# Order-check result moved to another PSUM bank, with its flag computed earlier and awaited by GpSimd, in a gather/segment-max graph layer with residual LayerNorm

A Trainium2 kernel in raw Bass, reviewed for correctness before it was run.

## The reference

~~~python
import numpy as np
import jax
import jax.numpy as jnp
def _softmax(x, axis=-1):
    return jax.nn.softmax(x, axis=axis)
def _gelu(x):
    return jax.nn.gelu(x, approximate=True)
def _silu(x):
    return jax.nn.silu(x)
def _sigmoid(x):
    return jax.nn.sigmoid(x)
def _layernorm(x, axis=-1, eps=1e-05):
    m = jnp.mean(x, axis=axis, keepdims=True)
    v = jnp.var(x, axis=axis, keepdims=True)
    return (x - m) / jnp.sqrt(v + eps)
def _scatter_add(tgt, idx, src, axis=0):
    return tgt.at[idx].add(src)
def _segment_sum(src, seg, n):
    return jax.ops.segment_sum(src, seg, n)
kernel_name = 'mk_gnn_resnorm_d1_gnn_r8_04a72b'
def setup_inputs(seed: int=0):
    np.random.seed(seed)
    _w = jnp.asarray
    def _rec_inputs():
        import jax
        import jax.numpy as jnp
        _gk = jax.random.key(seed)
        x = -0.0008691 + 1 * jax.random.normal(jax.random.fold_in(_gk, 1), (6250, 128), jnp.float32)
        _s = jax.random.randint(jax.random.fold_in(_gk, 2), (100000,), 0, 6250, jnp.int32)
        _d = jax.random.randint(jax.random.fold_in(_gk, 3), (100000,), 0, 6250, jnp.int32)
        _loop = jnp.arange(6250, dtype=jnp.int32)
        src = jnp.concatenate([_s, _d, _loop])
        dst = jnp.concatenate([_d, _s, _loop])
        _o = jnp.argsort(dst, stable=True)
        src = src[_o]
        dst = dst[_o]
        return (x, src, dst)
    x, src, dst = _rec_inputs()
    def _L0_gnn_setup():
        import jax, jax.numpy as jnp
        import numpy as np
        N_NODES = 1250
        N_EDGES = 80000
        IN_CH = 128
        OUT_CH = 128
        key = jax.random.key(seed)
        k1, k2, k3, k4 = jax.random.split(key, 4)
        x = jax.random.normal(k1, (N_NODES, IN_CH), dtype=jnp.float32)
        edge_index = jax.random.randint(k2, (2, N_EDGES), 0, N_NODES, dtype=jnp.int64)
        bound = 1.0 / np.sqrt(2 * IN_CH)
        W = jax.random.uniform(k3, (OUT_CH, 2 * IN_CH), dtype=jnp.float32, minval=-bound, maxval=bound)
        b = jax.random.uniform(k4, (OUT_CH,), dtype=jnp.float32, minval=-bound, maxval=bound)
        return {'x': x, 'W': W, 'b': b, 'edge_index': edge_index}
    _L0_gnn_all = _L0_gnn_setup()
    _L0_gnn_in = {k: v for k, v in _L0_gnn_all.items() if k in ('W', 'b')}
    del _L0_gnn_all
    return {'x': x, 'src': src, 'dst': dst, 'L0_gnn_W': _L0_gnn_in['W'], 'L0_gnn_b': _L0_gnn_in['b']}
def reference(x, src, dst, L0_gnn_W, L0_gnn_b):
    import jax
    import jax.numpy as jnp
    def _L0_gnn_ref(x, W, b, edge_index):
        import jax, jax.numpy as jnp
        import numpy as np
        N_NODES = 1250
        N_EDGES = 80000
        IN_CH = 128
        OUT_CH = 128
        src, dst = (edge_index[0], edge_index[1])
        x_i = x[dst]
        x_j = x[src]
        feat = jnp.concatenate([x_i, x_j - x_i], axis=-1)
        msg = feat @ W.T + b
        out = jax.ops.segment_max(msg, dst, num_segments=x.shape[0])
        return jnp.where(jnp.isfinite(out), out, 0.0)
    edge_index = jnp.stack([src, dst])
    x = _layernorm(x + _L0_gnn_ref(x, L0_gnn_W, L0_gnn_b, edge_index), axis=-1)
    return x
_drawn_inputs = setup_inputs
def setup_inputs(seed=0):
    import zlib
    import numpy as np
    out = dict(_drawn_inputs(seed))
    spreads = {}
    factors = {}
    for name, (base, spread) in spreads.items():
        noise = np.random.default_rng([zlib.crc32(name.encode()), seed]).standard_normal(out[name].shape)
        drawn = base * np.exp(spread * noise) if base else spread * noise
        out[name] = jnp.asarray(drawn.astype(out[name].dtype))
    for name, factor in factors.items():
        out[name] = (out[name] * factor).astype(out[name].dtype)
    return out
~~~

## The kernel before

This version failed with a data race:

~~~text
PsumBankConflict: PSUM bank conflict (core 0): PE WRITE(p_small) and the earlier DVE READ(p_small) both use PSUM bank 6, partitions 0-31, and nothing orders them: the earlier instruction is DVE instruction #2521 and engine PE is only synchronized with DVE instructions through #2520. Two engines may not access one 2048-byte PSUM bank within the same 32-partition quadrant at the same time, reads included and whether or not their bytes overlap (here partitions 0-127 on DVE and 0-0 on PE): the bank is one single-ported RAM per partition and the hardware does not arbitrate. On trn2 the NEFF runs to completion and NRT reports TRAINIUM_NC_ERROR_TYPE_PSUM_COLLISION (NRT_EXEC_COMPLETED_WITH_ERR, code 1004), a colliding read can return corrupted data and a colliding Activation or DVE write is mostly dropped; measured for every pairing of a PE write, an Activation read or write and a DVE read or write in one block, clean across quadrants and across banks. Order the two with a semaphore wait, or put them on different banks. (neuron-cc's scheduler fences such pairs, in a pass concourse does not run; Tile serializes the accesses to each PSUM bank.)
Prior Instruction I-2959 : DVE TensorCopy wait:S[s_pfull]>=1 out=[dt.float32@full_capT_set:[[128, 128], [1, 128]]] in=[dt.float32@p_small_set:[[512, 128], [1, 128]]]  update:S[s_dve]++1
[cut]
~~~

~~~python
from contextlib import ExitStack
import concourse.bass as bass
from concourse import mybir
P = 128
F32 = mybir.dt.float32
BF16 = mybir.dt.bfloat16
I32 = mybir.dt.int32
I16 = mybir.dt.int16
ALU = mybir.AluOpType
ACT = mybir.ActivationFunctionType
AX_X = mybir.AxisListType.X
F32_MAX = 3.4028234663852886e38
ROUND = 12582912.0
FAR = float(1 << 20)
EPS = 1e-5
def largest_divisor(n, most):
    return max(d for d in range(1, most + 1) if n % d == 0)
def build(nc, x, src, dst, W, b, out):
    N, D = x.shape
    E, = src.shape
    HI = largest_divisor(N, P - 1)
    LO = N // HI
    EDGE_COLS = -(-E // P)
    LAST_COLS = E - (P - 1) * EDGE_COLS
    U = largest_divisor(EDGE_COLS // 2, 16)
    GU = U - 1
    BLOCKS = EDGE_COLS // U
    PAIRS = BLOCKS // 2
    PICKED = BLOCKS - 2
    assert PAIRS * 2 * U == EDGE_COLS and 0 < LAST_COLS <= EDGE_COLS and D == P
    HISTORY_ROWS = P * EDGE_COLS
    LOWEST_ROW = HISTORY_ROWS
    SPARE_ROW = HISTORY_ROWS + 1
    GROUP = 4
    GROUPS = -(-LO // GROUP)
    CHUNK_GROUPS = [0, 2, 5, 8, 11, GROUPS]
    CHUNKS = len(CHUNK_GROUPS) - 1
    CHUNK_LO = [min(g * GROUP, LO) for g in CHUNK_GROUPS]
    HOTS = 5
    HOT_LO = LO // HOTS
    HALF = P // 2
    WARM_UP = 24
    TAIL = 4
    HI_SPLIT = [(0, HI // 16 * 16), (HI // 16 * 16, HI)]
    EDGE_SPLIT = [(0, 112), (112, P - 1)]
    EDGE_LOADS = 2 * len(EDGE_SPLIT) + 5
    table = nc.dram_tensor("table", [N, D], F32, kind="Internal").ap()
    history = nc.dram_tensor("history", [SPARE_ROW + P, D], F32, kind="Internal").ap()
    history_cols = history[0:HISTORY_ROWS, :].rearrange("(p k) d -> p (k d)", p=P)
    x_rows = x.rearrange("(h l) d -> h (l d)", l=LO)
    table_rows = table.rearrange("(h l) d -> h (l d)", l=LO)
    out_rows = out.rearrange("(h l) d -> h (l d)", l=LO)
    with ExitStack() as ctx:
        def sb(name, shape, dt=F32):
            return ctx.enter_context(nc.sbuf_tensor(name, shape, dt))
        def ps(name, shape):
            return ctx.enter_context(nc.psum_tensor(name, shape, F32))
        def sem(name):
            return ctx.enter_context(nc.semaphore(name))
        x_sb = sb("x_sb", [P, LO, D])
        parts01 = x_sb[:, :, :].rearrange("p l d -> p (l d)").bitcast(BF16).rearrange(
            "p (s l d) -> p s l d", s=2, d=D)
        part2 = sb("part2", [P, LO, D], BF16)
        parts = [parts01[:, 0], parts01[:, 1], part2[:, :, :]]
        xT = sb("xT", [P, LO, HI])
        M = sb("M", [P, LO, D])
        w_sb = sb("w_sb", [P, 2 * D])
        w_diff = sb("w_diff", [P, D])
        w2T = sb("w2T", [P, D])
        wdT = sb("wdT", [P, D])
        b_row = sb("b_row", [1, GROUP * D])
        one_row = sb("one_row", [1, P])
        lowest = sb("lowest", [1, D])
        ident = sb("ident", [P, P])
        before = sb("before", [P, P])
        digit_i = sb("digit_i", [P, P], I32)
        digit = sb("digit", [P, P], BF16)
        zeros = sb("zeros", [P, P], BF16)
        eps = sb("eps", [P, 1])
        node_i = sb("node_i", [P, LO], I32)
        node = sb("node", [P, LO, HALF], I16)
        src_sb = sb("src_sb", [P, EDGE_COLS], I32)
        dst_f = sb("dst_f", [P, EDGE_COLS + 2])
        dst_i = dst_f[:, :].bitcast(I32)
        change = sb("change", [P, EDGE_COLS + 1])
        work = sb("work", [P, EDGE_COLS])
        col_i = work[:, :].bitcast(I32)
        hi_bf = sb("hi_bf", [P, EDGE_COLS], BF16)
        lo_bf = sb("lo_bf", [P, EDGE_COLS], BF16)
        stage = [sb(f"stage{i}", [P, U], I32) for i in range(2)]
        rows = [sb(f"rows{i}", [P, U, D]) for i in range(2)]
        running = [sb(f"running{i}", [P, U, D]) for i in range(2)]
        hot_hi = [sb(f"hot_hi{i}", [P, U, HI], BF16) for i in range(2)]
        hot_lo = [sb(f"hot_lo{i}", [P, U, LO], BF16) for i in range(2)]
        src_wide = sb("src_wide", [P, P])
        src_row = [sb(f"src_row{i}", [P, P], I16) for i in range(2)]
        hot_src = sb("hot_src", [P, 2, LO, P], BF16)
        slow_B = M[:, :, :].rearrange("p l d -> p (l d)")[:, 0:N]
        slow_max = hot_src[:, :, :, :].rearrange("p s l e -> p (s l e)").bitcast(F32)[:, 0:N]
        SLOW_HI = [(h, min(h + 512 // LO, HI)) for h in range(0, HI, 512 // LO)]
        size = rows[0][:, 0:2 * GROUP, :].rearrange("p (s u) d -> p s (u d)", s=2)
        finite = rows[1][:, :, :].rearrange("p u d -> p (u d)").bitcast(I32)
        y = running[0][:, :, :].rearrange("p u d -> p (u d)")
        count = sb("count", [P, LO])
        upto = sb("upto", [P, LO])
        rowsum = sb("rowsum", [P, 1])
        offset = sb("offset", [P, 1])
        end_idx = sb("end_idx", [P, LO], I32)
        nonempty = sb("nonempty", [P, LO])
        ones_lo = sb("ones_lo", [P, LO])
        flags = sb("flags", [P, 2])
        caps = sb("caps", [P, 2])
        full_bc = sb("full_bc", [P, P])
        full_capT = sb("full_capT", [P, P])
        first_end = sb("first_end", [P, 1])
        has_end = sb("has_end", [P, 1])
        falls = sb("falls", [P, 1])
        ones_col = sb("ones_col", [P, 1])
        unsorted_i = sb("unsorted_i", [1, 1], I32)
        base_i = sb("base_i", [P, 2], I32)
        base_f = sb("base_f", [P, 2])
        fix_from = sb("fix_from", [P, 1])
        fix_to = sb("fix_to", [P, 1])
        fix_from_i = sb("fix_from_i", [P, 1], I32)
        fix_to_i = sb("fix_to_i", [P, 1], I32)
        fix_rows = sb("fix_rows", [P, D])
        fixed = sb("fixed", [P, D])
        carryT = sb("carryT", [P, P + 1])
        stats = sb("stats", [P, LO, 6])
        mean_var = sb("mean_var", [P, LO, 2])
        std = sb("std", [P, LO])
        rstd = sb("rstd", [P, LO])
        shift = sb("shift", [P, LO])
        p_xT = [ps(f"p_xT{i}", [P, 512]) for i in range(2)]
        p_picked = p_xT
        p_B = [ps(f"p_B{i}", [P, 512]) for i in range(2)]
        p_A = p_B
        p_w = ps("p_w", [P, 512])
        p_src = p_w
        p_count = ps("p_count", [P, 512])
        p_small = ps("p_small", [P, 512])
        p_carry = ps("p_carry", [P, 512])
        s_const = sem("s_const")
        s_x = [sem(f"s_x{c}") for c in range(CHUNKS)]
        s_x_again = [sem(f"s_x_again{c}") for c in range(CHUNKS)]
        s_w = sem("s_w")
        s_edges_clear = sem("s_edges_clear")
        s_edges = sem("s_edges")
        s_node_i = sem("s_node_i")
        s_node = sem("s_node")
        s_dst = sem("s_dst")
        s_change = sem("s_change")
        s_zeros = sem("s_zeros")
        s_wdiff = sem("s_wdiff")
        s_order = sem("s_order")
        s_porder = sem("s_porder")
        s_unsorted = sem("s_unsorted")
        s_slow_pB = sem("s_slow_pB")
        s_slow_B = sem("s_slow_B")
        s_slow_edges = sem("s_slow_edges")
        s_slow_turned = sem("s_slow_turned")
        s_slow_rows = sem("s_slow_rows")
        s_slow_out = sem("s_slow_out")
        s_pw = sem("s_pw")
        s_wT = sem("s_wT")
        s_pxT = sem("s_pxT")
        s_xT = sem("s_xT")
        s_pB = sem("s_pB")
        s_B = sem("s_B")
        s_part = [sem(f"s_part{i}") for i in range(3)]
        s_rest = [sem(f"s_rest{i}") for i in range(2)]
        s_pA = sem("s_pA")
        s_A = sem("s_A")
        s_table = [sem(f"s_table{c}") for c in range(CHUNKS)]
        s_dve = sem("s_dve")
        s_lowest = sem("s_lowest")
        s_lowest_out = sem("s_lowest_out")
        s_fullbc = sem("s_fullbc")
        s_pfull = sem("s_pfull")
        s_staged = sem("s_staged")
        s_go = sem("s_go")
        s_rows = [sem(f"s_rows{i}") for i in range(2)]
        s_rows_tail = [sem(f"s_rows_tail{i}") for i in range(-(-GU // TAIL))]
        s_steps = sem("s_steps")
        s_hot = sem("s_hot")
        s_counted = sem("s_counted")
        s_wide = sem("s_wide")
        s_psrc = sem("s_psrc")
        s_src_row = sem("s_src_row")
        s_hot_src = sem("s_hot_src")
        s_picked = sem("s_picked")
        s_history = [sem(f"s_history{i}") for i in range(2)]
        s_rowsum = sem("s_rowsum")
        s_poffset = sem("s_poffset")
        s_ends = sem("s_ends")
        s_fix_read = sem("s_fix_read")
        s_pT = sem("s_pT")
        s_carryT = sem("s_carryT")
        s_pcarry = sem("s_pcarry")
        s_fixed = sem("s_fixed")
        s_fix_written = sem("s_fix_written")
        s_max = [sem(f"s_max{g}") for g in range(GROUPS)]
        s_sum = sem("s_sum")
        s_y = sem("s_y")
        s_size = sem("s_size")
        s_finite = sem("s_finite")
        s_var = sem("s_var")
        s_std = sem("s_std")
        s_shift = sem("s_shift")
        s_normed = sem("s_normed")
        s_out = sem("s_out")
        block = ctx.enter_context(nc.Block())
        LAST = (BLOCKS - 1) % 2
        def group_lo(g):
            return g * GROUP, min((g + 1) * GROUP, LO)
        def chunk_of(g):
            return max(c for c in range(CHUNKS) if CHUNK_GROUPS[c] <= g)
        @block.sync
        def _(sp):
            sp.dma_start(w_sb[:, :], W).then_inc(s_w, 16)
            def load_x(c, done):
                for h0, h1 in HI_SPLIT:
                    sp.dma_start(x_sb[h0:h1, CHUNK_LO[c]:CHUNK_LO[c + 1], :],
                                 x_rows[h0:h1, CHUNK_LO[c] * D:CHUNK_LO[c + 1] * D]).then_inc(done, 16)
            for c in range(CHUNKS):
                load_x(c, s_x[c])
            sp.wait_ge(s_edges_clear, 3)
            dst_main = dst[0:(P - 1) * EDGE_COLS].rearrange("(p k) -> p k", k=EDGE_COLS)
            dst_next = dst[EDGE_COLS:EDGE_COLS * P - EDGE_COLS].rearrange("(p k) -> p k", k=EDGE_COLS)
            for p0, p1 in EDGE_SPLIT:
                sp.dma_start(dst_i[p0:p1, 1:EDGE_COLS + 1], dst_main[p0:p1, :]).then_inc(s_edges, 16)
            sp.dma_start(dst_i[P - 1:P, 1:LAST_COLS + 1],
                         dst[(P - 1) * EDGE_COLS:E].rearrange("(a k) -> a k", a=1)).then_inc(s_edges, 16)
            sp.dma_start(dst_i[1:P, 0:1], dst_main[0:P - 1, EDGE_COLS - 1:EDGE_COLS],
                         allow_slow_non_contiguous=True).then_inc(s_edges, 16)
            sp.dma_start(dst_i[0:P - 2, EDGE_COLS + 1:EDGE_COLS + 2], dst_next[:, 0:1],
                         allow_slow_non_contiguous=True).then_inc(s_edges, 16)
            sp.dma_start(dst_i[P - 2:P - 1, EDGE_COLS + 1:EDGE_COLS + 2],
                         dst[(P - 1) * EDGE_COLS:(P - 1) * EDGE_COLS + 1].rearrange("(a k) -> a k", a=1)
                         ).then_inc(s_edges, 16)
            src_main = src[0:(P - 1) * EDGE_COLS].rearrange("(p k) -> p k", k=EDGE_COLS)
            for p0, p1 in EDGE_SPLIT:
                sp.dma_start(src_sb[p0:p1, :], src_main[p0:p1, :]).then_inc(s_edges, 16)
            sp.dma_start(src_sb[P - 1:P, 0:LAST_COLS],
                         src[(P - 1) * EDGE_COLS:E].rearrange("(a k) -> a k", a=1)).then_inc(s_edges, 16)
            for c in range(CHUNKS):
                sp.wait_ge(s_B, CHUNK_GROUPS[c + 1])
                for h0, h1 in HI_SPLIT:
                    sp.dma_start(table_rows[h0:h1, CHUNK_LO[c] * D:CHUNK_LO[c + 1] * D],
                                 M[h0:h1, CHUNK_LO[c]:CHUNK_LO[c + 1], :]).then_inc(s_table[c], 16)
            for k in range(GROUP):
                sp.dma_start(b_row[0:1, k * D:(k + 1) * D], b.rearrange("(a d) -> a d", a=1)).then_inc(s_w, 16)
            sp.wait_ge(s_lowest, 1)
            sp.dma_start(history[LOWEST_ROW:LOWEST_ROW + 1, :], lowest[0:1, :]).then_inc(s_lowest_out, 16)
            def write_history(j, par, u0=0, u1=U):
                sp.wait_ge(s_steps, j * U + u1)
                sp.dma_start(history_cols[:, bass.ds(j * (U * D) + u0 * D, (u1 - u0) * D)],
                             running[par][:, u0:u1, :].rearrange("p u d -> p (u d)")
                             ).then_inc(s_history[par], 16)
            with sp.Fori(0, PAIRS - 1) as i:
                for par in range(2):
                    write_history(i * 2 + par, par)
            write_history(BLOCKS - 2, 0)
            write_history(BLOCKS - 1, 1, 0, 2 * TAIL)
            write_history(BLOCKS - 1, 1, 2 * TAIL, U)
            sp.wait_ge(s_picked, PICKED)
            sp.wait_ge(s_fix_read, 16)
            for c in range(CHUNKS):
                load_x(c, s_x_again[c])
            for g in range(GROUPS):
                l0, l1 = group_lo(g)
                sp.wait_ge(s_normed, l1)
                for h0, h1 in HI_SPLIT:
                    sp.dma_start(out_rows[h0:h1, l0 * D:l1 * D], M[h0:h1, l0:l1, :]).then_inc(s_out, 16)
            sp.wait_ge(s_out, 16 * len(HI_SPLIT) * GROUPS)
        @block.gpsimd
        def _(pool):
            pool.memset(ident[:, :], 0.0).then_inc(s_const, 1)
            pool.memset(before[:, :], 0.0).then_inc(s_const, 1)
            pool.memset(dst_i[:, LAST_COLS + 1:EDGE_COLS + 2], N).then_inc(s_edges_clear, 1)
            pool.memset(dst_i[:, 0:1], -1).then_inc(s_edges_clear, 1)
            pool.memset(src_sb[:, LAST_COLS:EDGE_COLS], 0).then_inc(s_edges_clear, 1)
            pool.wait_ge(s_const, 2)
            pool.affine_select(out=ident[:, :], in_=ident[:, :], compare_op=ALU.not_equal, fill=1.0,
                               base=0, pattern=[[-1, P]], channel_multiplier=1).then_inc(s_const, 1)
            pool.affine_select(out=before[:, :], in_=before[:, :], compare_op=ALU.is_ge, fill=1.0,
                               base=0, pattern=[[-1, P]], channel_multiplier=1).then_inc(s_const, 1)
            pool.iota(digit_i[:, :], pattern=[[1, P]], base=0, channel_multiplier=0).then_inc(s_const, 1)
            pool.iota(col_i, pattern=[[1, EDGE_COLS]], base=0, channel_multiplier=0).then_inc(s_const, 1)
            pool.iota(base_i[:, 0:1], pattern=[[0, 1]], base=0, channel_multiplier=EDGE_COLS).then_inc(s_const, 1)
            pool.iota(base_i[:, 1:2], pattern=[[0, 1]], base=SPARE_ROW, channel_multiplier=1
                      ).then_inc(s_const, 1)
            pool.iota(node_i[:, :], pattern=[[1, LO]], base=0, channel_multiplier=LO).then_inc(s_node_i, 1)
            pool.wait_ge(s_node_i, 1)
            pool.tensor_copy(node[:, :, :], node_i[:, :].unsqueeze(2).to_broadcast([P, LO, HALF])
                             ).then_inc(s_node, 1)
            pool.wait_ge(s_edges, 16 * EDGE_LOADS)
            pool.tensor_copy(dst_f[:, :], dst_i[:, :]).then_inc(s_dst, 1)
            for c in range(CHUNKS):
                pool.wait_ge(s_table[c], 16 * len(HI_SPLIT))
            def gather_row(par, u, landed):
                pool.indirect_dma_start(
                    out=rows[par][:, u, :], out_offset=None, in_=table[:, :],
                    in_offset=bass.IndirectOffsetOnAxis(ap=stage[par][:, u:u + 1], axis=0),
                ).then_inc(landed, 16)
            def clear_to_gather(j):
                pool.wait_ge(s_staged, j + 1)
                pool.wait_ge(s_steps, (j - 1) * U)
                pool.sem_inc(s_go, 1)
            for par in range(2):
                pool.wait_ge(s_staged, par + 1)
                for u in range(U):
                    gather_row(par, u, s_rows[par])
            with pool.Fori(1, PAIRS - 1) as i:
                for par in range(2):
                    clear_to_gather(i * 2 + par)
                    for u in range(GU):
                        gather_row(par, u, s_rows[par])
            clear_to_gather(BLOCKS - 2)
            for u in range(GU):
                gather_row(0, u, s_rows[0])
            clear_to_gather(BLOCKS - 1)
            for u in range(GU):
                gather_row(1, u, s_rows_tail[u // TAIL])
            for par in range(2):
                pool.wait_ge(s_history[par], 16 * (PAIRS + par))
            pool.wait_ge(s_lowest_out, 16)
            pool.indirect_dma_start(
                out=fix_rows[:, :], out_offset=None, in_=history[0:HISTORY_ROWS, :],
                in_offset=bass.IndirectOffsetOnAxis(ap=fix_from_i[:, 0:1], axis=0)).then_inc(s_fix_read, 16)
            pool.wait_ge(s_fixed, 1)
            pool.indirect_dma_start(
                out=history[:, :], out_offset=bass.IndirectOffsetOnAxis(ap=fix_to_i[:, 0:1], axis=0),
                in_=fixed[:, :], in_offset=None).then_inc(s_fix_written, 16)
            pool.wait_ge(s_fix_written, 16)
            pool.wait_ge(s_ends, 1)
            unsorted = pool.value_load(unsorted_i[0:1, 0:1], min_val=0, max_val=1)
            with pool.If(unsorted > 0):
                pool.wait_ge(s_slow_rows, GROUPS + 1)
                for h0, h1 in HI_SPLIT:
                    pool.dma_start(history[0:N, :].rearrange("(h l) d -> h (l d)", l=LO)[h0:h1, :],
                                   M[h0:h1, :, :].rearrange("p l d -> p (l d)")).then_inc(s_slow_out, 16)
                pool.wait_ge(s_slow_out, 16 * len(HI_SPLIT))
            for g in range(GROUPS):
                l0, l1 = group_lo(g)
                for l in range(l0, l1):
                    pool.indirect_dma_start(
                        out=M[:, l, :], out_offset=None, in_=history[0:LOWEST_ROW + 1, :],
                        in_offset=bass.IndirectOffsetOnAxis(ap=end_idx[:, l:l + 1], axis=0),
                    ).then_inc(s_max[g], 16)
        @block.scalar
        def _(act):
            for g in range(GROUPS):
                l0, l1 = group_lo(g)
                act.wait_ge(s_pB, g + 1)
                act.copy(M[0:HI, l0:l1, :].rearrange("p l d -> p (l d)"),
                         p_B[g % 2][0:HI, 0:(l1 - l0) * D]).then_inc(s_B, 1)
            def stage_block(j, i, par, first):
                if not first:
                    act.wait_ge(s_rows[par], (i - 1) * (16 * GU) + 16 * U)
                act.copy(stage[par][:, :], src_sb[:, bass.ds(j * U, U)]).then_inc(s_staged, 1)
            def src_to_row(q, par):
                if isinstance(q, int) and q == 0:
                    pass
                else:
                    act.wait_ge(s_psrc, q)
                act.copy(src_wide[:, :], src_sb[:, bass.ds(q * U + (2 * U + GU), 1)].to_broadcast([P, P])
                         ).then_inc(s_wide, 1)
                act.wait_ge(s_psrc, q + 1)
                if not (isinstance(q, int) and q < 2):
                    act.wait_ge(s_hot_src, (q - 1) * HOTS)
                act.copy(src_row[par][:, :], p_src[:, 0:P]).then_inc(s_src_row, 1)
            act.wait_ge(s_edges, 16 * EDGE_LOADS)
            for par in range(2):
                stage_block(par, 0, par, True)
            act.wait_ge(s_pxT, GROUPS)
            act.wait_ge(s_B, GROUPS)
            for n in range(3):
                for c in range(CHUNKS):
                    l0, l1 = CHUNK_LO[c], CHUNK_LO[c + 1]
                    if n:
                        act.wait_ge(s_rest[n - 1], c + 1)
                    act.copy(parts[n][0:HI, l0:l1, :], M[0:HI, l0:l1, :]).then_inc(s_part[n], 1)
            for q in range(2):
                src_to_row(q, q)
            with act.Fori(1, PAIRS - 1) as i:
                for par in range(2):
                    stage_block(i * 2 + par, i, par, False)
                for par in range(2):
                    src_to_row(i * 2 + par, par)
            for par in range(2):
                stage_block(BLOCKS - 2 + par, PAIRS - 1, par, False)
            def scale_and_shift(g):
                l0, l1 = group_lo(g)
                act.wait_ge(s_shift, g + 1)
                for l in range(l0, l1):
                    act.activation(M[0:HI, l, :], x_sb[0:HI, l, :], ACT.Identity,
                                   scale=rstd[0:HI, l:l + 1], bias=shift[0:HI, l:l + 1]).then_inc(s_normed, 1)
            for g in range(GROUPS):
                l0, l1 = group_lo(g)
                w = (l1 - l0) * D
                act.wait_ge(s_sum, g + 1)
                if g >= 2:
                    act.wait_ge(s_finite, g - 1)
                act.activation(size[0:HI, g % 2, 0:w], M[0:HI, l0:l1, :].rearrange("p l d -> p (l d)"),
                               ACT.Abs).then_inc(s_size, 1)
                if g:
                    scale_and_shift(g - 1)
                act.wait_ge(s_var, g + 1)
                act.activation(std[0:HI, l0:l1], mean_var[0:HI, l0:l1, 1], ACT.Sqrt,
                               bias=eps[0:HI, 0:1]).then_inc(s_std, 1)
            scale_and_shift(GROUPS - 1)
        @block.tensor
        def _(pe):
            pe.wait_ge(s_zeros, 1)
            for _ in range(WARM_UP):
                pe.matmul(p_count[:, 0:P], zeros[:, :], zeros[:, :], start=True, stop=True)
            pe.wait_ge(s_const, 4)
            pe.wait_ge(s_wdiff, 1)
            pe.transpose(p_w[:, 0:D], w_sb[:, D:2 * D], ident[:, :]).then_inc(s_pw, 1)
            pe.transpose(p_w[:, D:2 * D], w_diff[:, :], ident[:, :]).then_inc(s_pw, 1)
            def transpose_x(g):
                l0, l1 = group_lo(g)
                pe.wait_ge(s_x[chunk_of(g)], 16 * len(HI_SPLIT))
                if g >= 2:
                    pe.wait_ge(s_xT, g - 1)
                for l in range(l0, l1):
                    mm = pe.transpose(p_xT[g % 2][:, (l - l0) * HI:(l - l0 + 1) * HI],
                                      x_sb[0:HI, l, :], ident[0:HI, 0:HI])
                mm.then_inc(s_pxT, 1)
            def project_B(g):
                l0, l1 = group_lo(g)
                pe.wait_ge(s_xT, g + 1)
                if g == 0:
                    pe.wait_ge(s_wT, 2)
                if g >= 2:
                    pe.wait_ge(s_B, g - 1)
                for l in range(l0, l1):
                    mm = pe.matmul(p_B[g % 2][0:HI, (l - l0) * D:(l - l0 + 1) * D], xT[:, l, :], w2T[:, :],
                                   start=True, stop=True)
                mm.then_inc(s_pB, 1)
            transpose_x(0)
            for g in range(GROUPS):
                if g + 1 < GROUPS:
                    transpose_x(g + 1)
                project_B(g)
            def turn_src(q):
                pe.wait_ge(s_wide, q + 1)
                if not (isinstance(q, int) and q == 0):
                    pe.wait_ge(s_src_row, q)
                pe.transpose(p_src[:, 0:P], src_wide[:, :], ident[:, :]).then_inc(s_psrc, 1)
            def pick_rows(q, par):
                if not (isinstance(q, int) and q < 2):
                    pe.wait_ge(s_steps, (q + 1) * U)
                for l in range(LO):
                    if l % HOT_LO == 0:
                        pe.wait_ge(s_hot_src, q * HOTS + (l // HOT_LO + 1))
                    for n in range(3):
                        mm = pe.matmul(p_picked[par][:, 0:D], hot_src[0:HI, par, l, :], parts[n][0:HI, l, :],
                                       start=(l == 0 and n == 0), stop=(l == LO - 1 and n == 2))
                mm.then_inc(s_picked, 1)
            def count_block(j, par):
                pe.wait_ge(s_hot, (j + 1) * 2)
                for u in range(U):
                    mm = pe.matmul(p_count[0:HI, 0:LO], hot_hi[par][:, u, :], hot_lo[par][:, u, :],
                                   start=False, stop=False, skip_group_check=True)
                mm.then_inc(s_counted, 1)
            pe.matmul(p_count[0:HI, 0:LO], zeros[:, 0:HI], zeros[:, 0:LO], start=True, stop=False,
                      skip_group_check=True)
            turn_src(0)
            turn_src(1)
            pe.wait_ge(s_part[2], CHUNKS)
            pick_rows(0, 0)
            turn_src(2)
            pick_rows(1, 1)
            for j in range(3):
                count_block(j, j % 2)
            def rows_and_counts(j, par):
                turn_src(j)
                count_block(j, par)
                pick_rows(j - 1, 1 - par)
            rows_and_counts(3, 1)
            with pe.Fori(2, PAIRS - 1) as i:
                for par in range(2):
                    rows_and_counts(i * 2 + par, par)
            pe.wait_ge(s_fullbc, 1)
            pe.transpose(p_small[:, 0:P], full_bc[:, :], ident[:, :]).then_inc(s_pfull, 1)
            count_block(BLOCKS - 2, 0)
            count_block(BLOCKS - 1, 1)
            pick_rows(PICKED - 1, 1)
            pe.wait_ge(s_order, 1)
            pe.matmul(p_small[0:1, P + 1:P + 2], falls[:, 0:1], ones_col[:, 0:1],
                      start=True, stop=True).then_inc(s_porder, 1)
            pe.wait_ge(s_rowsum, 1)
            pe.matmul(p_small[0:HI, P:P + 1], before[0:HI, 0:HI], rowsum[0:HI, 0:1],
                      start=True, stop=True).then_inc(s_poffset, 1)
            pe.wait_ge(s_steps, EDGE_COLS)
            pe.transpose(p_carry[:, 0:P], running[LAST][:, U - 1, :], ident[:, :]).then_inc(s_pT, 1)
            pe.wait_ge(s_carryT, 1)
            pe.transpose(p_carry[:, P:2 * P], carryT[:, 0:P], ident[:, :]).then_inc(s_pcarry, 1)
            pe.wait_ge(s_unsorted, 1)
            unsorted = pe.value_load(unsorted_i[0:1, 0:1], min_val=0, max_val=1)
            with pe.If(unsorted > 0):
                for c, (h0, h1) in enumerate(SLOW_HI):
                    if c >= 2:
                        pe.wait_ge(s_slow_B, c - 1)
                    pe.matmul(p_B[c % 2][:, 0:(h1 - h0) * LO], w2T[:, :],
                              xT[:, :, h0:h1].rearrange("c l h -> c h l"),
                              start=True, stop=True).then_inc(s_slow_pB, 1)
                pe.wait_ge(s_slow_edges, 1)
                for g in range(GROUPS):
                    l0, l1 = group_lo(g)
                    if g >= 2:
                        pe.wait_ge(s_slow_rows, g - 1)
                    for l in range(l0, l1):
                        mm = pe.transpose(p_B[g % 2][0:HI, (l - l0) * D:(l - l0 + 1) * D],
                                          slow_max[:, :].rearrange("p (h l) -> p h l", l=LO)[:, :, l],
                                          ident[:, :])
                    mm.then_inc(s_slow_turned, 1)
                pe.wait_ge(s_slow_rows, GROUPS)
            pe.wait_ge(s_w, 16 * (1 + GROUP))
            for g in range(GROUPS):
                l0, l1 = group_lo(g)
                if g >= 2:
                    pe.wait_ge(s_sum, g - 1)
                pe.matmul(p_A[g % 2][0:HI, 0:(l1 - l0) * D], one_row[0:1, 0:HI], b_row[0:1, 0:(l1 - l0) * D],
                          start=True, stop=False, skip_group_check=True)
                for l in range(l0, l1):
                    mm = pe.matmul(p_A[g % 2][0:HI, (l - l0) * D:(l - l0 + 1) * D], xT[:, l, :], wdT[:, :],
                                   start=False, stop=True, skip_group_check=True)
                mm.then_inc(s_pA, 1)
        @block.vector
        def _(dve):
            done = [0]
            def chain(ins):
                done[0] += 1
                ins.then_inc(s_dve, 1)
                dve.wait_ge(s_dve, done[0])
            dve.memset(zeros[:, :], 0.0).then_inc(s_zeros, 1)
            dve.memset(lowest[:, :], -F32_MAX).then_inc(s_lowest, 1)
            dve.memset(eps[:, :], EPS)
            dve.memset(ones_lo[:, :], 1.0)
            dve.memset(ones_col[:, :], 1.0)
            dve.memset(one_row[:, :], 1.0)
            dve.memset(end_idx[:, :], 0)
            dve.memset(carryT[:, 0:1], 0.0)
            chain(dve.memset(running[1][:, U - 1, :], 0.0))
            dve.wait_ge(s_w, 16)
            dve.tensor_tensor(w_diff[:, :], w_sb[:, 0:D], w_sb[:, D:2 * D], ALU.subtract).then_inc(s_wdiff, 1)
            dve.wait_ge(s_pw, 2)
            dve.tensor_copy(w2T[:, :], p_w[:, 0:D]).then_inc(s_wT, 1)
            dve.tensor_copy(wdT[:, :], p_w[:, D:2 * D]).then_inc(s_wT, 1)
            for g in range(GROUPS):
                l0, l1 = group_lo(g)
                dve.wait_ge(s_pxT, g + 1)
                dve.tensor_copy(xT[:, l0:l1, :].rearrange("p l h -> p (l h)"),
                                p_xT[g % 2][:, 0:(l1 - l0) * HI]).then_inc(s_xT, 1)
            dve.wait_ge(s_dst, 1)
            dve.wait_ge(s_const, 8)
            chain(dve.tensor_tensor(change[:, :], dst_f[:, 1:EDGE_COLS + 2], dst_f[:, 0:EDGE_COLS + 1],
                                    ALU.not_equal))
            chain(dve.tensor_copy(work[:, :], col_i))
            dve.tensor_reduce(flags[:, 1:2], change[:, 0:EDGE_COLS], AX_X, ALU.max)
            chain(dve.scalar_tensor_tensor(out=work[:, :], in0=change[:, 1:EDGE_COLS + 1], scalar=-FAR,
                                           in1=work[:, :], op0=ALU.mult, op1=ALU.add))
            dve.tensor_reduce(first_end[:, :], work[:, :], AX_X, ALU.min)
            chain(dve.tensor_copy(flags[:, 0:1], change[:, 0:1]))
            chain(dve.memset(change[:, 0:1], 1.0))
            for t in (change, flags):
                o = caps if t is flags else change
                chain(dve.tensor_scalar(o[:, :], t[:, :], -2.0, 1.0, ALU.mult, ALU.add))
                chain(dve.tensor_scalar(o[:, :], o[:, :], F32_MAX, None, ALU.mult))
            dve.tensor_copy(full_bc[:, :], caps[:, 1:2].to_broadcast([P, P])).then_inc(s_fullbc, 1)
            def subtract_part(n):
                for c in range(CHUNKS):
                    l0, l1 = CHUNK_LO[c], CHUNK_LO[c + 1]
                    dve.wait_ge(s_part[n], c + 1)
                    if n == 0:
                        dve.wait_ge(s_table[c], 16 * len(HI_SPLIT))
                    dve.tensor_tensor(M[0:HI, l0:l1, :], M[0:HI, l0:l1, :], parts[n][0:HI, l0:l1, :],
                                      ALU.subtract).then_inc(s_rest[n], 1)
            def one_hot_src(q, par):
                dve.wait_ge(s_src_row, q + 1)
                if not (isinstance(q, int) and q < 2):
                    dve.wait_ge(s_picked, q - 1)
                row = src_row[par][:, :].rearrange("p (a e) -> p a e", e=HALF)
                for h in range(HOTS):
                    l0 = h * HOT_LO
                    dve.tensor_tensor(
                        hot_src[:, par, l0:l0 + HOT_LO, :].rearrange("p l (a e) -> p l a e", e=HALF),
                        row.unsqueeze(1).to_broadcast([P, HOT_LO, 2, HALF]),
                        node[:, l0:l0 + HOT_LO, :].unsqueeze(2).to_broadcast([P, HOT_LO, 2, HALF]),
                        ALU.is_equal).then_inc(s_hot_src, 1)
            def one_hots_dst(j, par):
                if not (isinstance(j, int) and j < 2):
                    dve.wait_ge(s_counted, j - 1)
                for hot, dig, width in ((hot_hi, hi_bf, HI), (hot_lo, lo_bf, LO)):
                    dve.tensor_tensor(hot[par][:, :, :],
                                      dig[:, bass.ds(j * U, U)].unsqueeze(2).to_broadcast([P, U, width]),
                                      digit[:, 0:width].unsqueeze(1).to_broadcast([P, U, width]),
                                      ALU.is_equal).then_inc(s_hot, 1)
            def fold(j, i, par, tail=False):
                first = isinstance(j, int) and j < 2
                if not tail:
                    dve.wait_ge(s_rows[par], i * (16 * GU) + 16 * U)
                if not first:
                    dve.wait_ge(s_history[par], i * 16)
                for u in range(U):
                    earlier = running[par][:, u - 1, :] if u else running[1 - par][:, U - 1, :]
                    row = rows[par][:, u, :]
                    if tail and u < GU and u % TAIL == 0:
                        dve.wait_ge(s_rows_tail[u // TAIL], 16 * (min(u + TAIL, GU) - u))
                    if u == GU and not first:
                        dve.wait_ge(s_picked, j - 1)
                        row = p_picked[par][:, 0:D]
                    if not (first and j == 0 and u == 0):
                        dve.wait_ge(s_steps, j * U + u)
                    dve.scalar_tensor_tensor(out=running[par][:, u, :], in0=earlier,
                                             scalar=change[:, bass.ds(j * U + u, 1)],
                                             in1=row, op0=ALU.min, op1=ALU.max).then_inc(s_steps, 1)
            subtract_part(0)
            dst_own = dst_f[:, 1:EDGE_COLS + 1]
            dve.tensor_copy(digit[:, :], digit_i[:, :])
            chain(dve.tensor_scalar(work[:, :], dst_own, (LO - 1) / 2.0, 1.0 / LO, ALU.subtract, ALU.mult))
            chain(dve.tensor_scalar(work[:, :], work[:, :], ROUND, None, ALU.add))
            chain(dve.tensor_scalar(work[:, :], work[:, :], ROUND, None, ALU.subtract))
            subtract_part(1)
            fold(0, 0, 0)
            dve.wait_ge(s_node, 1)
            one_hot_src(0, 0)
            dve.tensor_copy(hi_bf[:, :], work[:, :])
            chain(dve.scalar_tensor_tensor(out=lo_bf[:, :], in0=work[:, :], scalar=-float(LO), in1=dst_own,
                                           op0=ALU.mult, op1=ALU.add))
            one_hots_dst(0, 0)
            fold(1, 0, 1)
            one_hot_src(1, 1)
            one_hots_dst(1, 1)
            fold(2, 1, 0)
            for j in range(2, 5):
                one_hots_dst(j, j % 2)
            def block_work(j, i, par):
                one_hot_src(j - 1, 1 - par)
                fold(j, i, par)
                one_hots_dst(j + 2, par)
            block_work(3, 1, 1)
            with dve.Fori(2, PAIRS - 1) as i:
                for par in range(2):
                    block_work(i * 2 + par, i, par)
            one_hot_src(PICKED - 1, 1)
            fold(BLOCKS - 2, PAIRS - 1, 0)
            chain(dve.tensor_copy(base_f[:, :], base_i[:, :]))
            chain(dve.tensor_scalar(has_end[:, :], first_end[:, :], 0.0, None, ALU.is_lt))
            chain(dve.scalar_tensor_tensor(out=first_end[:, :], in0=has_end[:, :], scalar=FAR,
                                           in1=first_end[:, :], op0=ALU.mult, op1=ALU.add))
            chain(dve.tensor_tensor(fix_from[:, :], first_end[:, :], base_f[:, 0:1], ALU.add))
            chain(dve.tensor_tensor(fix_to[:, :], fix_from[:, :], base_f[:, 1:2], ALU.subtract))
            chain(dve.scalar_tensor_tensor(out=fix_to[:, :], in0=fix_to[:, :], scalar=has_end[:, 0:1],
                                           in1=base_f[:, 1:2], op0=ALU.mult, op1=ALU.add))
            dve.tensor_copy(fix_from_i[:, :], fix_from[:, :])
            chain(dve.tensor_copy(fix_to_i[:, :], fix_to[:, :]))
            chain(dve.tensor_tensor(work[:, :], dst_f[:, 1:EDGE_COLS + 1], dst_f[:, 0:EDGE_COLS], ALU.is_lt))
            dve.tensor_reduce(falls[:, :], work[:, :], AX_X, ALU.max).then_inc(s_order, 1)
            dve.wait_ge(s_pfull, 1)
            chain(dve.tensor_copy(full_capT[:, :], p_small[:, 0:P]))
            dve.wait_ge(s_counted, BLOCKS)
            chain(dve.tensor_copy(count[0:HI, :], p_count[0:HI, 0:LO]))
            chain(dve.tensor_tensor_scan(upto[0:HI, :], ones_lo[0:HI, :], count[0:HI, :], 0.0,
                                         ALU.mult, ALU.add))
            dve.tensor_copy(rowsum[0:HI, :], upto[0:HI, LO - 1:LO]).then_inc(s_rowsum, 1)
            chain(dve.tensor_scalar(nonempty[0:HI, :], count[0:HI, :], 0.0, None, ALU.is_gt))
            chain(dve.tensor_scalar(upto[0:HI, :], upto[0:HI, :], -1.0 - LOWEST_ROW, None, ALU.add))
            fold(BLOCKS - 1, PAIRS - 1, 1, tail=True)
            dve.wait_ge(s_poffset, 1)
            chain(dve.tensor_copy(offset[0:HI, :], p_small[0:HI, P:P + 1]))
            chain(dve.scalar_tensor_tensor(out=upto[0:HI, :], in0=upto[0:HI, :], scalar=offset[0:HI, 0:1],
                                           in1=nonempty[0:HI, :], op0=ALU.add, op1=ALU.mult))
            dve.tensor_scalar(end_idx[0:HI, :], upto[0:HI, :], float(LOWEST_ROW), None, ALU.add
                              ).then_inc(s_ends, 1)
            dve.wait_ge(s_pT, 1)
            dve.tensor_tensor_scan(carryT[:, 1:P + 1], full_capT[:, :], p_carry[:, 0:P], 0.0,
                                   ALU.min, ALU.max).then_inc(s_carryT, 1)
            dve.wait_ge(s_pcarry, 1)
            dve.wait_ge(s_fix_read, 16)
            dve.scalar_tensor_tensor(out=fixed[:, :], in0=p_carry[:, P:2 * P], scalar=caps[:, 0:1],
                                     in1=fix_rows[:, :], op0=ALU.min, op1=ALU.max).then_inc(s_fixed, 1)
            dve.wait_ge(s_porder, 1)
            dve.tensor_scalar(unsorted_i[:, :], p_small[0:1, P + 1:P + 2], 0.0, None, ALU.is_gt
                              ).then_inc(s_unsorted, 1)
            dve.wait_ge(s_unsorted, 1)
            unsorted = dve.value_load(unsorted_i[0:1, 0:1], min_val=0, max_val=1)
            with dve.If(unsorted > 0):
                for c, (h0, h1) in enumerate(SLOW_HI):
                    dve.wait_ge(s_slow_pB, c + 1)
                    dve.tensor_copy(slow_B[:, h0 * LO:h1 * LO], p_B[c % 2][:, 0:(h1 - h0) * LO]
                                    ).then_inc(s_slow_B, 1)
                dve.memset(slow_max, -F32_MAX)
                dve.drain()
                with dve.Fori(0, E) as e:
                    s = dve.value_load(src[bass.ds(e, 1)].rearrange("(a k) -> a k", a=1), min_val=0, max_val=N - 1)
                    d = dve.value_load(dst[bass.ds(e, 1)].rearrange("(a k) -> a k", a=1), min_val=0, max_val=N - 1)
                    dve.tensor_tensor(slow_max[:, bass.ds(d, 1)], slow_max[:, bass.ds(d, 1)],
                                      slow_B[:, bass.ds(s, 1)], ALU.max)
                    dve.drain()
                dve.memset(falls[:, :], 0.0).then_inc(s_slow_edges, 1)
                for g in range(GROUPS):
                    l0, l1 = group_lo(g)
                    dve.wait_ge(s_slow_turned, g + 1)
                    dve.tensor_copy(M[0:HI, l0:l1, :].rearrange("p l d -> p (l d)"),
                                    p_B[g % 2][0:HI, 0:(l1 - l0) * D]).then_inc(s_slow_rows, 1)
                dve.wait_ge(s_fix_written, 16)
                dve.tensor_copy(end_idx[0:HI, :], node_i[0:HI, :]).then_inc(s_slow_rows, 1)
            def norm_factors(g):
                l0, l1 = group_lo(g)
                dve.wait_ge(s_std, g + 1)
                chain(dve.reciprocal(rstd[0:HI, l0:l1], std[0:HI, l0:l1]))
                dve.scalar_tensor_tensor(out=shift[0:HI, l0:l1], in0=mean_var[0:HI, l0:l1, 0], scalar=-1.0,
                                         in1=rstd[0:HI, l0:l1], op0=ALU.mult, op1=ALU.mult).then_inc(s_shift, 1)
            for g in range(GROUPS):
                l0, l1 = group_lo(g)
                w = (l1 - l0) * D
                m = M[0:HI, l0:l1, :].rearrange("p l d -> p (l d)")
                xs = x_sb[0:HI, l0:l1, :].rearrange("p l d -> p (l d)")
                dve.wait_ge(s_max[g], 16 * (l1 - l0))
                dve.wait_ge(s_pA, g + 1)
                dve.wait_ge(s_x_again[chunk_of(g)], 16 * len(HI_SPLIT))
                dve.tensor_tensor(m, m, p_A[g % 2][0:HI, 0:w], ALU.add).then_inc(s_sum, 1)
                if g:
                    norm_factors(g - 1)
                dve.wait_ge(s_sum, g + 1)
                dve.tensor_tensor(y[0:HI, 0:w], m, xs, ALU.add).then_inc(s_y, 1)
                dve.wait_ge(s_size, g + 1)
                dve.tensor_scalar(finite[0:HI, 0:w], size[0:HI, g % 2, 0:w], F32_MAX, None, ALU.is_lt
                                  ).then_inc(s_finite, 1)
                dve.wait_ge(s_finite, g + 1)
                dve.wait_ge(s_y, g + 1)
                chain(dve.copy_predicated(xs, finite[0:HI, 0:w], y[0:HI, 0:w]))
                for l in range(l0, l1):
                    s = dve.bn_stats(stats[0:HI, l, :], x_sb[0:HI, l, :])
                chain(s)
                for l in range(l0, l1):
                    s = dve.bn_aggr(mean_var[0:HI, l, :], stats[0:HI, l, :])
                s.then_inc(s_var, 1)
            norm_factors(GROUPS - 1)
_INS = ['x', 'src', 'dst', 'L0_gnn_W', 'L0_gnn_b']
_OUTS = [((6250, 128), 'float32')]
def kernel(**inputs):
    import numpy as np
    import concourse.bacc as bacc
    from concourse.bass_utils import run_bass_kernel_spmd
    nc = bacc.Bacc("TRN2", target_bir_lowering=False, num_devices=1)
    arrays, args = {}, []
    for name in _INS:
        a = np.ascontiguousarray(inputs[name])
        arrays[f"in_{name}_dram"] = a
        args.append(nc.dram_tensor(f"in_{name}_dram", a.shape, mybir.dt.from_np(a.dtype), kind="ExternalInput").ap())
    for i, (shape, dtype) in enumerate(_OUTS):
        args.append(nc.dram_tensor(f"out_{i}_dram", shape, mybir.dt.from_np(np.dtype(dtype)), kind="ExternalOutput").ap())
    build(nc, *args)
    r = run_bass_kernel_spmd(nc, [arrays], core_ids=[0])
    return r.results[0]["out_0_dram"]
~~~

## The change

The kernel computes an edge-max graph layer over dst-sorted edges. It also counts descents in dst, so that unsorted edges can take a slow branch. The change moves the one-element descent count out of `p_small` into the bank of `p_w`/`p_src`, which is idle by then, so that PE no longer writes `p_small` beside VectorE's read of the transposed caps. VectorE computes `unsorted_i` right after `end_idx`, and GpSimd waits for `s_unsorted` before it loads the flag.

~~~diff
--- before.py
+++ after.py
@@ -136,8 +136,9 @@
         p_B = [ps(f"p_B{i}", [P, 512]) for i in range(2)]
         p_A = p_B
         p_w = ps("p_w", [P, 512])
         p_src = p_w
+        p_order = p_w
         p_count = ps("p_count", [P, 512])
         p_small = ps("p_small", [P, 512])
         p_carry = ps("p_carry", [P, 512])
         s_const = sem("s_const")
@@ -333,8 +334,9 @@
                 out=history[:, :], out_offset=bass.IndirectOffsetOnAxis(ap=fix_to_i[:, 0:1], axis=0),
                 in_=fixed[:, :], in_offset=None).then_inc(s_fix_written, 16)
             pool.wait_ge(s_fix_written, 16)
             pool.wait_ge(s_ends, 1)
+            pool.wait_ge(s_unsorted, 1)
             unsorted = pool.value_load(unsorted_i[0:1, 0:1], min_val=0, max_val=1)
             with pool.If(unsorted > 0):
                 pool.wait_ge(s_slow_rows, GROUPS + 1)
                 for h0, h1 in HI_SPLIT:
@@ -488,9 +490,9 @@
             count_block(BLOCKS - 2, 0)
             count_block(BLOCKS - 1, 1)
             pick_rows(PICKED - 1, 1)
             pe.wait_ge(s_order, 1)
-            pe.matmul(p_small[0:1, P + 1:P + 2], falls[:, 0:1], ones_col[:, 0:1],
+            pe.matmul(p_order[0:1, 0:1], falls[:, 0:1], ones_col[:, 0:1],
                       start=True, stop=True).then_inc(s_porder, 1)
             pe.wait_ge(s_rowsum, 1)
             pe.matmul(p_small[0:HI, P:P + 1], before[0:HI, 0:HI], rowsum[0:HI, 0:1],
                       start=True, stop=True).then_inc(s_poffset, 1)
@@ -675,18 +677,18 @@
             chain(dve.scalar_tensor_tensor(out=upto[0:HI, :], in0=upto[0:HI, :], scalar=offset[0:HI, 0:1],
                                            in1=nonempty[0:HI, :], op0=ALU.add, op1=ALU.mult))
             dve.tensor_scalar(end_idx[0:HI, :], upto[0:HI, :], float(LOWEST_ROW), None, ALU.add
                               ).then_inc(s_ends, 1)
+            dve.wait_ge(s_porder, 1)
+            dve.tensor_scalar(unsorted_i[:, :], p_order[0:1, 0:1], 0.0, None, ALU.is_gt
+                              ).then_inc(s_unsorted, 1)
             dve.wait_ge(s_pT, 1)
             dve.tensor_tensor_scan(carryT[:, 1:P + 1], full_capT[:, :], p_carry[:, 0:P], 0.0,
                                    ALU.min, ALU.max).then_inc(s_carryT, 1)
             dve.wait_ge(s_pcarry, 1)
             dve.wait_ge(s_fix_read, 16)
             dve.scalar_tensor_tensor(out=fixed[:, :], in0=p_carry[:, P:2 * P], scalar=caps[:, 0:1],
                                      in1=fix_rows[:, :], op0=ALU.min, op1=ALU.max).then_inc(s_fixed, 1)
-            dve.wait_ge(s_porder, 1)
-            dve.tensor_scalar(unsorted_i[:, :], p_small[0:1, P + 1:P + 2], 0.0, None, ALU.is_gt
-                              ).then_inc(s_unsorted, 1)
             dve.wait_ge(s_unsorted, 1)
             unsorted = dve.value_load(unsorted_i[0:1, 0:1], min_val=0, max_val=1)
             with dve.If(unsorted > 0):
                 for c, (h0, h1) in enumerate(SLOW_HI):
~~~

## The check

The check is the build for the chip, then a run in the instruction-level simulator with its race detector on. The run must end, and the outputs must be finite and agree with the reference within bounds. The ways it can end:

A. it passes
B. a data race: two accesses to the same memory (SBUF, PSUM or DRAM) that nothing orders, a PSUM bank conflict among them
C. a semaphore race: a wait that different increments can meet, or an increment or clear that is not ordered with a wait and can change what the wait sees
D. deadlock or hang: instructions wait on each other for ever, whether the build finds the cycle, the simulator stops, or the run times out
E. NaN or inf turns up in an output or on the way
F. wrong values: finite, but they differ from the reference by more than the check allows
G. a read of memory that was never written or still holds another tile's data, or an access out of bounds
H. the build refuses the kernel: no space, an operand or instruction that the hardware rules do not allow, or a check of the builder such as low-precision accumulation
I. the chip stops the program with an error

## The review, before the run

Sizes: E = 206250, EDGE_COLS = 1612, LAST_COLS = 1526, U = 13, GU = 12, BLOCKS = 124, PAIRS = 62, PICKED = 122, HI = 125, LO = 50, GROUPS = 13.

**New use of the `p_w` bank (least trusted).** Its earlier users are the two weight transposes and `turn_src` on PE, VectorE's copies into `w2T` and `wdT`, and `act.copy(src_row[par][:, :], p_src[:, 0:P])` on ScalarE.
- The last `turn_src` is q = 121, and the last ScalarE read raises `s_src_row` to 122.
- VectorE's `one_hot_src(121, 1)` waits for `s_src_row` 122 before it raises `s_hot_src` to 610.
- PE's `pick_rows(121, 1)` waits for up to 610, and it stands before the `p_order` matmul. `s_order` is raised later still on VectorE. The ScalarE read is therefore ordered before the PE write, and before VectorE's read too.
- VectorE reads `p_order` after `dve.wait_ge(s_porder, 1)`. PE writes nothing to this bank afterwards, because the slow path and the bias pass use `p_B`.

**`p_small`.** The caps transpose is read by `chain(dve.tensor_copy(full_capT...))`. The only later PE write is the offset matmul, behind `pe.wait_ge(s_rowsum, 1)`. VectorE raises `s_rowsum` after that chained read, so the reported conflict is closed. The offset read waits for `s_poffset`, and no PE write follows.

**Other late PSUM uses.**
- `p_carry`: the second transpose waits for `s_carryT`, raised by the scan that reads the first half.
- `p_A`: PE waits for `s_sum` ≥ g-1 before it reuses a bank. The old ScalarE reads of `p_B` are ordered by `s_part[2]`.
- `p_count` is read after `s_counted` 124, and nothing writes it again.
- A later start clears no written-bits that are still needed.

**`unsorted_i`.** VectorE writes it once. PE, GpSimd and VectorE each wait for `s_unsorted` before `value_load`. `s_ends` alone could not have ordered the GpSimd load, and the added wait does.

**Deadlock.** PE's order is porder, poffset, `s_steps` 1612, pT, `s_carryT`, pcarry, `s_unsorted`. VectorE's order is rowsum, last fold, poffset, ends, porder, unsorted, pT, carryT, pcarry, fixed. GpSimd needs history, then `s_fixed`, `s_ends` and `s_unsorted`. There is no cycle.

**Tail counts.**
- `s_history[0]` reaches 16·62 and `s_history[1]` 16·63, which matches `16 * (PAIRS + par)`.
- Each of the three `s_rows_tail` receives 64, as waited.
- `s_rows[0]` reaches 61·192 + 208, as fold 122 asks.
- `s_w` reaches 80. `s_x_again[c]` reaches 32. `s_out` reaches 416.

**Reused SBUF.**
- `x_sb` is reloaded after `s_picked` 122, when no matmul still reads `parts`.
- `size` and `finite` reuse `rows` after the folds.
- `y` reuses `running[0]`. Its history DMA is ordered through GpSimd's `s_history` wait and `s_max`.
- `M` is refilled after the table DMAs and the part copies, by way of `s_table`, `s_part[2]` and the folds.
- ScalarE overwrites `M` of group g-1 while VectorE works on group g, so those two are disjoint.

**Values.** Sorted dst, the leading -1 and the trailing N give no descent, so `falls` is 0 and every engine skips the slow branch. Padding has high digit 125, which no one-hot column matches. Counts and row numbers stay below 2^24. The carry scan resets partitions that contain a change, and `caps[:, 0:1]` gates the carry into each first end. Spare-row scatters are unique and in range. Self-loops make every segment nonempty.

**Reads and operands.** `end_idx` partitions 125–127 are zeroed, so the gathers stay in bounds. The new matmul and compare have the same shapes and dtypes as before, and the old version built and ran to this point. Remaining doubt lies in the tail, which the earlier run never reached, including a read of `p_count` whose group is never marked stopped.

Chances: A 87%, B 4%, C 1%, D 2%, E 1%, F 2%, G 1%, H 1%, I 1%.

Forecast: A

## The result

The version passed the check.

## Why

**The bank that failed before.** The earlier report decides the cause. A PE write to `p_small` on partition 0 was not ordered with VectorE's read into `full_capT`. PE was synchronized only through the VectorE instruction before that read. In code order that instruction is the `falls` reduction, which raises `s_order`, and `pe.wait_ge(s_order, 1)` was the only new wait before the descent matmul. Using different columns did not help, because the conflict is judged by bank and 32-partition quadrant.

**`p_small` now.** Two PE writes remain. The caps transpose is read by VectorE after `dve.wait_ge(s_pfull, 1)`. The offset matmul stands behind `pe.wait_ge(s_rowsum, 1)`, which VectorE raises after the chained `full_capT` copy. If PE issued the offset matmul before that wait, the same conflict would return.

**The bank that took over.** `p_order` is `p_w`, which is also `p_src`. Its last other user is ScalarE's copy for q = 121, which brings `s_src_row` to 122.
- `one_hot_src(121, 1)` waits for 122 and then raises `s_hot_src` to 610.
- `pick_rows(121, 1)` waits for up to 121·5 + 5 = 610, and it precedes the descent matmul in PE's stream.

The ScalarE read is therefore ordered before the PE write through VectorE. VectorE reads the cell after `dve.wait_ge(s_porder, 1)`, and PE writes nothing more to that bank.

**Choices that, by the code, would have left a conflict.** In the `p_count` bank, PE's write would be unordered against VectorE's `count` copy, which comes after `s_order` in code. In `p_carry`, the waits before the `running` transpose, `s_steps` the last of them, are all met by instructions ahead of VectorE's read of the descent cell, so the transpose could run beside that read. Neither variant was run.

**The flag.** Before the change, VectorE wrote `unsorted_i` after the instruction that raises `s_fixed`. GpSimd's waits on `s_fix_written` and `s_ends` therefore did not cover that write, and `value_load` could read too soon. The earlier run stopped before this place. Now `pool.wait_ge(s_unsorted, 1)` stands before the load, as it already did on PE and VectorE. Whether moving the write ahead of `s_fixed` would have been enough without that wait is not shown.

**No cycle.** VectorE's moved wait needs the descent matmul. That matmul needs `s_order`, which VectorE raises much earlier. PE's `pick_rows(121, 1)` before it needs `s_steps` 122·13 = 1586, which is reached before the last two folds. PE's later wait on `s_unsorted` is met by an instruction that stands before VectorE's wait for `s_pT`.

**Values.** dst is sorted, the head is filled with -1 and the tail with N, so `falls` is 0 and the slow branches are skipped. The one-element matmul has `start=True`, and no accumulation is open in its bank.

**Not settled.** By the code, these inputs never enter the three `If(unsorted > 0)` bodies, so the slow path is not run. The pass covers the tail of the fast path as a whole. It does not show whether the detector would have reported the flag's race once the bank conflict was gone.

## On a chip

The pass shows no unordered bank access in the simulator. On a chip, the Trainium skill's PSUM page says that a missed collision still lets the run finish, with status 1004 and possibly wrong data. No chip run is shown, and by the code the unsorted-edge branch was not entered in the run that passed.

## The review in hindsight

The forecast was right. The deciding step was to follow the new tenant of the `p_w` bank back to its last ScalarE reader. The review found the order through a third engine: `s_src_row` 122, then `s_hot_src` 610, then `pick_rows(121, 1)`, which stands before the matmul. It did not settle for the bank looking idle.

It also checked what stayed in `p_small` and found `s_rowsum` raised after the chained read. It saw that `s_ends` alone could not order GpSimd's load of the flag.

The remaining doubt, about the untested tail and `p_count` being read from a group never marked stopped, did not matter in this run. No real flaw shows in the steps that carried the forecast.

## What to carry to other kernels

When a PSUM result moves to another bank, list every earlier and later user of the new bank on each engine, and find the waits that order the moved accesses against each engine's last use before them and first use after them, even if the order passes through a third engine. Disjoint columns do not separate two engines: the Trainium skill's PSUM page says to guard by bank and quadrant. When a flag is read by several engines, check that each has a wait that covers the write itself, since a nearby semaphore may be raised before that write. After a run that stopped at its first race, recheck the code behind that point, because that run did not test it.
